# A change to a kernel

A Trainium2 kernel in raw Bass. Each change is traced through the code before it is run; then its result is given, and at the end why.

## The inputs

From the reference program:

~~~python
kernel_name = 'mk_macaron_d1_jaxref_r2_a7ff87'
~~~

The reference program's inputs, by name, type and shape:

~~~text
L0_attn_x: float32 [1, 4096, 1024]
L0_attn_W_in: float32 [2048, 1024]
L0_attn_conv_w: float32 [1024, 4]
L0_attn_conv_b: float32 [1024]
L0_attn_W_xproj: float32 [96, 1024]
L0_attn_W_dt: float32 [1024, 64]
L0_attn_b_dt: float32 [1024]
L0_attn_A_log: float32 [1024, 16]
L0_attn_Dskip: float32 [1024]
L0_attn_W_out: float32 [1024, 1024]
L0_ffn_weight: float32 [1024, 1024]
L0_ffn_bias: float32 [1024]
~~~

## The kernel

This version passes the check below. Parts that the changes do not touch are left out, as marked.

~~~python
from contextlib import ExitStack
import concourse.bass as bass
from concourse import mybir
ALU = mybir.AluOpType
ACT = mybir.ActivationFunctionType
AX_X = mybir.AxisListType.X
F32 = mybir.dt.float32
F16 = mybir.dt.float16
I32 = mybir.dt.int32
RADD = bass.bass_isa.ReduceOp.add
RABSMAX = bass.bass_isa.ReduceOp.absmax
P = 128
L, D = 4096, 1024
NS = 16
R = 64
G = D // P
HALF = 512
# ... lines 18 to 20 left out
T2 = 256
C2 = L // T2
TT2 = T2 // P
# ... lines 24 to 31 left out
def wait(eng, sem, count):
    if isinstance(count, int) and count <= 0:
        return
    eng.wait_ge(sem, count)
def wait_alone(eng, sem, count):
    if not isinstance(count, int):
        eng.wait_ge(sem, 1)
    wait(eng, sem, count)
def row_stats(dve, nc, row, stats, mv, vn, idle, chain, ready, read, k):
    for h in range(2):
        ins = nc.vector.bn_stats(stats[:, 6 * h:6 * h + 6], row[:, h * HALF:(h + 1) * HALF])
# ... lines 43 to 56 left out
def first_pass(nc, sem, ins, tern, wu_all, consts, ident, split_dram, dram):
    with ExitStack() as ctx:
        def sb(name, shape, dt=F32):
            return ctx.enter_context(nc.sbuf_tensor(name, shape, dt))
# ... lines 61 to 69 left out
        x1 = [sb(f"x1_{i}", [P, D]) for i in range(2)]
        xn = [sb(f"xn{i}", [P, D]) for i in range(2)]
        xt = sb("xt", [P, 2, G, P], F16)
        xz = [sb(f"xz{i}", [P, 2, 2, G, T2], F16) for i in range(2)]
# ... lines 74 to 85 left out
        dtu = [late2[:, (2 + i) * T1:(3 + i) * T1] for i in range(2)]
# ... lines 87 to 100 left out
        minus_half = consts["minus_half"]
        def bank(name, shape=(P, HALF)):
# ... lines 103 to 141 left out
        def last(k):
            return isinstance(k, int) and k + 1 >= L // P
# ... lines 144 to 153 left out
        def turned(k, f_on):
            if isinstance(k, int):
                return 0 < k <= L // P
            return f_on
        def had_u(i, j):
            before = i if j else i - 1
            return not isinstance(i, int) or 0 <= before < C1
        ITEMS, PER_STEP = 24, 3
        def w_items(i, j):
            if not isinstance(i, int) or i > 0:
# ... lines 164 to 180 left out
        with nc.Block() as block:
            @block.sync
            def _(sp):
# ... lines 184 to 189 left out
                def load_x(k, b, row):
                    wait_alone(sp, xn_done[0], k - 1)
                    wait_alone(sp, xb_done, k - 1)
                    sp.dma_start(xin[b][:], ins["x"][bass.ds(row, P), :]).then_inc(x_loaded[b], 16)
# ... lines 194 to 216 left out
                def s_stores(d, j, phase):
                    for v, kind, g in s_units(j, phase, "xcy") + s_units_before(j, phase):
                        if kind == "x":
                            wait_alone(sp, s_free[v % 2], d * NU + v // 2 + 1)
                            sp.dma_start(dram["b"][bass.ds(d * 2, 2)].rearrange("h n t -> n h t"),
                                         xdbl[R:R + NS, :].rearrange("n (h t) -> n h t", h=2)).then_inc(b_stored, 16)
                        if kind == "c":
                            wait_alone(sp, s_free[v % 2], d * NU + v // 2 + 1)
                            with nc.allow_non_contiguous_dma(reason="64 bytes a token"):
                                sp.dma_start(dram["ct"][bass.ds(d * T1, T1), :].rearrange("(t p) n -> p t n", p=P),
                                             ct[:]).then_inc(ct_stored, 16)
                        if kind == "y" and g % 2:
                            wait_alone(sp, s_free[v % 2], d * NU + v // 2 + 1)
                            sp.dma_start(dram["y0"][bass.ds(d * T1, T1), (g - 1) * P:(g + 1) * P].rearrange(
                                "(t p) n -> p t n", p=P), y0[g // 2 % 2]).then_inc(y0_stored[g // 2 % 2], 16)
                        if kind == "d":
                            wait_alone(sp, dt_done, d * G + g + 1)
                            wait_alone(sp, dtu_done, d * G + g + 1)
                            for name, tile in (("dt", dt), ("dtu", dtu)):
                                sp.dma_start(dram[name][bass.ds(d * 2, 2), :, g].rearrange("h p t -> p h t"),
                                             tile[g % 2][:].rearrange("p (h t) -> p h t", h=2)
                                             ).then_inc(dt_stored[g % 2], 16)
                def step(i, par, j, f_on, u_on, s_on):
# ... lines 240 to 247 left out
                    if j == 0 and turned(k, f_on):
                        for b in range(2):
                            wait_alone(sp, tr_split[1][b], k)
                        for a in range(2):
                            sp.dma_start(dram["xz"][bass.ds(i * 2, 2), a].rearrange("h p n -> p h n"),
                                         xz[par][:, a].rearrange("p h k t -> p h (k t)")).then_inc(xz_stored[par], 16)
                    if k == 2:
                        sp.wait_ge(const_done, 1)
                        sp.dma_start(dram["hb"], half_bias[:]).then_inc(hb_stored, 16)
                    if f_on:
                        wait_alone(sp, x1_done, k * 2 + 2)
                        sp.dma_start(dram["x1"][bass.ds(k * P, P), :], x1[j % 2][:]).then_inc(x1_stored[j % 2], 16)
# ... lines 260 to 275 left out
            def _(pool):
# ... lines 277 to 288 left out
                def s_work(d, dpar, j, phase):
                    for v, kind, g in s_units_before(j, phase):
# ... lines 291 to 293 left out
                        nc.gpsimd.tensor_tensor(dtu[g % 2], dt[g % 2][:], u[dpar][:, g, :], ALU.mult).then_inc(dtu_done, 1)
                def step(i, par, j, f_on, u_on, s_on):
                    k = (i + 1) * TT1 + j
                    if f_on:
# ... lines 298 to 300 left out
                        if isinstance(k, int) and k == 0:
                            pool.wait_ge(const_done, 1)
                        nc.gpsimd.tensor_tensor(x1[j % 2][:], xin[j % 2][:], half_bias[:], ALU.add).then_inc(xb_done, 1)
# ... lines 304 to 317 left out
            def _(act):
# ... lines 319 to 326 left out
                def u_work(i, g):
# ... lines 328 to 330 left out
                    nc.scalar.activation(up[g % 2][:, 3:3 + T1], p_u[g % 2][:], ACT.Copy,
                                         scale=consts["u_scale"]).then_inc(up_done, 1)
# ... lines 333 to 340 left out
                def s_work(d, j, phase):
                    for v, kind, g in s_units(j, phase, "xd"):
# ... lines 343 to 348 left out
                        if kind == "d":
# ... lines 350 to 352 left out
                            if isinstance(d, int) and d == 0:
# ... lines 354 to 360 left out
                            nc.scalar.activation(ex[g % 2], ex[g % 2], ACT.Exp, scale=-1.0).then_inc(exp_done, 1)
# ... lines 362 to 384 left out
                def step(i, par, j, f_on, u_on, s_on):
# ... lines 386 to 403 left out
                    if f_on:
                        normalise(1, x1[j % 2][:], k)
# ... lines 406 to 421 left out
            def _(dve):
# ... lines 423 to 443 left out
                def s_work(d, dpar, j, phase):
                    for v, kind, g in s_units(j, phase, "cy") + s_units_before(j, phase):
# ... lines 446 to 451 left out
                        if kind == "y":
                            wait(dve, s_full[v % 2], d * NU + v // 2 + 1)
                            wait(dve, y0_stored[g // 2 % 2], (d * 2 + g // 4) * 16)
                            if isinstance(d, int) and d == 0:
# ... lines 456 to 475 left out
                def link(ins_):
                    steps[0] += 1
                    ins_.then_inc(w_small, 1)
# ... lines 479 to 482 left out
                def prologue():
# ... lines 484 to 486 left out
                    for h in range(4):
                        dve.wait_ge(ffn_loaded[h], 16)
                        ins_ = nc.vector.tensor_reduce(part[:, 3, h:h + 1], ffn_stage[:, h * 2 * D:(h + 1) * 2 * D], AX_X,
                                                       ALU.add, apply_absolute_value=True)
                    link(ins_)
# ... lines 492 to 496 left out
                    nc.vector.tensor_scalar(consts["ffn_scale"], tmp[:, 3, 0:1], 0.5 / XS, None, ALU.mult)
# ... lines 498 to 508 left out
                def factor(m):
# ... lines 510 to 514 left out
                    if m == 0:
                        link(nc.vector.tensor_scalar(consts["u_scale"], tmp[:, 0, 1:2], 1.0 / (WS * XS), None, ALU.mult))
                    if m == 1:
                        link(nc.vector.tensor_scalar(consts["half_z"], tmp[:, 1, 1:2], 0.5 / (WS * XS), None, ALU.mult))
                    if m == 2:
                        link(nc.vector.tensor_scalar(consts["out_scale"], tmp[:, 2, 1:2], consts["half_z"], 1.0 / WS,
# ... lines 521 to 540 left out
                def step(i, par, j, f_on, u_on, s_on):
# ... lines 542 to 554 left out
                    if f_on:
                        wait(dve, xb_done, k + 1)
                        for h in range(2):
                            wait(dve, ffn_full, k * 2 + h + 1)
                            nc.vector.scalar_tensor_tensor(out=x1[j % 2][:, h * HALF:(h + 1) * HALF], in0=p_ffn[h][:],
                                                           scalar=consts["ffn_scale"],
                                                           in1=x1[j % 2][:, h * HALF:(h + 1) * HALF],
                                                           op0=ALU.mult, op1=ALU.add).then_inc(x1_done, 1)
                        wait(dve, x1_done, k * 2 + 2)
                        row_stats(dve, nc, x1[j % 2], stats[1], mv[1], vn[1], small[:, 41:42], ln_chain[1], stats_ready[1],
# ... lines 565 to 581 left out
            def _(pe):
# ... lines 583 to 594 left out
                def ffn(k):
                    wait(pe, x1_done, k * 2)
                    for h in range(2):
                        for g in range(G):
                            if h == 0 and g % 2 == 0 and isinstance(k, int) and k == 0:
# ... lines 600 to 602 left out
                            for a in range(2):
                                mm = nc.tensor.matmul(p_ffn[h][:], xt[:, a, g, :], tern[:, g, h * HALF:(h + 1) * HALF],
# ... lines 605 to 616 left out
                def s_work(d, dpar, j, phase):
                    for v, kind, g in s_units(j, phase):
                        wait(pe, s_free[v % 2], d * NU + v // 2)
                        ps = p_s[v % 2]
                        if kind == "x":
                            if isinstance(d, int) and d == 0:
# ... lines 623 to 644 left out
                def step(i, par, j, f_on, u_on, s_on):
                    k = (i + 1) * TT1 + j
                    if turned(k, f_on):
                        turn(1, k - 1)
                    if f_on:
                        ffn(k)
                    if s_on:
                        s_work(i - 1, 1 - par, j, 0)
                    if u_on:
                        if j == 0:
                            for b in range(2):
                                wait(pe, tr_split[1][b], i * TT1 + TT1)
                            if isinstance(i, int) and i == 0:
                                pe.wait_ge(w_item_done, 8)
                        u_product(i, par, 2 * j)
                    if s_on:
                        s_work(i - 1, 1 - par, j, 1)
                    if f_on and not last(k):
                        turn(0, k + 1)
                    if u_on:
                        u_product(i, par, 2 * j + 1)
                    if s_on:
                        s_work(i - 1, 1 - par, j, 2)
                        s_work(i - 1, 1 - par, j, 3)
                drive(pe, step, prologue)
def second_pass(nc, sem, ins, tern, consts, ident, split_dram, dram, out):
    with ExitStack() as ctx:
        def sb(name, shape, dt=F32):
            return ctx.enter_context(nc.sbuf_tensor(name, shape, dt))
        wz = sb("wz", [P, 2, G, D], F16)
        wo = sb("wo", [P, 2, G, D], F16)
        neg_a = sb("neg_a", [P, G, NS])
# ... lines 677 to 684 stand in the diff
        dbu = [sb(f"dbu{i}", [P, G, T2]) for i in range(2)]
        h = [sb(f"h{i}", [P, G, T2]) for i in range(2)]
        y = [[sb(f"y{i}{t}", [P, D]) for t in range(TT2)] for i in range(2)]
        xz = sb("xz_2", [P, 2, G, T2], F16)
        x1 = [sb(f"x1_2{t}", [P, D]) for t in range(TT2)]
        q = [sb(f"q{i}", [P, HALF]) for i in range(2 * TT2)]
# ... lines 691 to 697 stand in the diff
        stats, mv, vn, sn = small[:, 0:12], small[:, 12:14], small[:, 14:16], small[:, 16:18]
        gs = [small[:, 20 + 8 * t:28 + 8 * t] for t in range(TT2)]
        def banks(name, n, shape=(P, HALF)):
            return [ctx.enter_context(nc.psum_tensor(f"{name}{i}", list(shape), F32)) for i in range(n)]
        p_da = banks("p_da", 2)
        p_ht = banks("p_ht", TT2, (P, D))
        p_g = banks("p_g", 2)
        const_loaded, a_done = (sem(n) for n in ("const_loaded2", "a_done"))
# ... lines 706 to 713 stand in the diff
        b_loaded = [sem(f"b2_loaded{i}") for i in range(2)]
        xz_loaded = sem("xz2_loaded")
        x1_loaded = [sem(f"x1_2_loaded{t}") for t in range(TT2)]
        da_done, dbu_done, scan_done, carry_done = (sem(n) for n in ("da_done", "dbu_done", "scan_done", "carry_done"))
        ht_full = [sem(f"ht_full{t}") for t in range(TT2)]
        y_added = [sem(f"y_added{t}") for t in range(TT2)]
        g_full = [sem(f"g_full{i}") for i in range(2)]
        g_free = [sem(f"g_free{i}") for i in range(2)]
        th_done, gate_done = sem("th_done"), sem("gate_done")
        tok_chain, tok_scale, y_scaled, hi_done = (sem(n) for n in ("tok_chain", "tok_scale", "y_scaled", "hi2_done"))
        abs_summed = sem("y_abs_summed")
        minus_set, hi_taken = sem("minus_ident_set"), sem("hi2_taken")
# ... lines 726 to 732 stand in the diff
               14: [("f", 0, 1)], 15: [("n", 1, 0), ("n", 1, 1)]}
        ZED = {2: [("z", 0, 0)], 3: [("z", 0, 1)], 11: [("z", 1, 0)], 12: [("z", 1, 1)]}
        HALVES = {("t", 0): 0, ("t", 1): 2, ("n", 0): 4, ("n", 1): 6}
        def halves_before(i, n):
            return [(j, kind, t) for on, j, kind, t in
                    ((flags(i)[1] and n == 5, i, "t", 0), (flags(i)[1] and n == 8, i, "t", 1),
                     (flags(i)[1] and n == 11, i, "n", 0), (flags(i)[0] and n == 0, i - 1, "n", 1)) if on]
        PARTED = tuple(range(1, NS))
        Y2_FIRST, MERGE = 2, NS
        Y_SUM, Y2_SUM = (1, 3, 5, 7, 9, 11, 13, MERGE, 15), (4, 6, 8, 10, 12, 14)
        SUMMED = tuple(n for n in PARTED if n != Y2_FIRST)
        def summed(c, n):
            if n in Y_SUM:
                return y_summed[c % 2], (c // 2 * len(Y_SUM) + Y_SUM.index(n) + 1) * 16
            return y2_summed, (c * len(Y2_SUM) + Y2_SUM.index(n) + 1) * 16
        def part_of(c, n):
            return c * len(SUMMED) + SUMMED.index(n)
        def flags(i):
            if isinstance(i, int):
                return 2 <= i, 1 <= i <= C2, i < C2
            return True, True, True
        def sequence(i):
            return [(n, *unit) for n in range(NS) for on, table in zip(flags(i), (FFN, OUT, ZED)) if on
                    for unit in table.get(n, [])]
        def base(i):
            if isinstance(i, int) and i < 2:
                return i * 2
            if isinstance(i, int) and i == C2 + 1:
                return base(C2) + 8
            return (i - 2) * 10 + 11
        def place(i, kind, t, x):
            at = [u[1:] for u in sequence(i)].index((kind, t, x))
            return at % 2, base(i) + at // 2
        def more(i):
            return not (isinstance(i, int) and i >= C2 - 1)
        def edge(i):
            return not (isinstance(i, int) and i + 2 >= C2)
        def drive(eng, body, prologue):
            prologue()
            for i in range(C2 + 2):
                body(i, i % 2)
        with nc.Block() as block:
            @block.sync
            def _(sp):
                def load_scan(c, par):
                    for t in range(TT2):
                        wait(sp, y_added[t], (c - 1) * NS)
                    with nc.allow_non_contiguous_dma(reason="64 bytes a token"):
# ... lines 781 to 795 stand in the diff
                        wait_alone(sp, g_full[b], m + 1)
                    for t in range(TT2):
                        sp.dma_start(y[par][t][:], dram["y0"][bass.ds(c * T2 + t * P, P), :]).then_inc(y_loaded[par], 16)
                def load_b(c, n):
                    wait_alone(sp, dbu_done, c * NS + n - NB)
                    s = n // NB % 2
                    sp.dma_start(bb[s][:].rearrange("p n t -> p (n t)"),
                                 dram["b"].rearrange("c n t -> c (n t)")[bass.ds(c, 1), n * T2:(n + NB) * T2]
                                 .to_broadcast([P, NB * T2])).then_inc(b_loaded[s], 16)
                def load_xz(c):
                    if not (isinstance(c, int) and c == 0):
                        b, m = place(c - 1, "z", 1, 1)
                        wait_alone(sp, g_full[b], m + 1)
                    for a in range(2):
                        sp.dma_start(xz[:, a].rearrange("p k t -> p (k t)"),
                                     dram["xz"][bass.ds(c, 1), a].rearrange("c p n -> p (c n)")).then_inc(xz_loaded, 16)
# ... lines 812 to 819 stand in the diff
                    if not (isinstance(c, int) and c < 2):
                        sp.wait_ge(edge_arg, 1)
                    with nc.allow_non_contiguous_dma(reason="a column"):
                        sp.dma_start(edge_dt[:, 0, :], dram["dt"][bass.ds(c, 1)].rearrange(
                            "c p g t -> p (c g) t")[:, :, 0]).then_inc(edge_loaded, 16)
                def load_w(k):
                    sp.dma_start((wz, wo)[k][:].rearrange("p a k m -> p (a k m)"), split_dram[k]).then_inc(w_loaded[k], 16)
                def prologue():
                    with nc.allow_non_contiguous_dma(reason="constants"):
                        sp.dma_start(neg_a[:], ins["A_log"].rearrange("(g p) n -> p g n", p=P)).then_inc(const_loaded, 16)
                    for f in range(2):
                        load_dt(0, 2 * f)
                        load_dt(0, 2 * f + 1)
                        load_dtu(0, f)
                    load_scan(0, 0)
                    load_b(0, 0)
                    load_edge(1)
                    load_y(0, 0)
                    load_xz(0)
# ... lines 839 to 845 stand in the diff
                        if z_on and n % NB == 0:
                            if n + NB < NS:
                                load_b(i, n + NB)
                            elif more(i):
                                load_b(i + 1, 0)
                        if isinstance(i, int) and i == 0 and n in (0, 5):
                            load_w(n // 5)
                        if z_on and more(i) and n == 2:
                            load_scan(i + 1, 1 - par)
                        if z_on and edge(i) and n == 6:
# ... lines 856 to 867 stand in the diff
                        if z_on and more(i) and n == 9:
                            load_y(i + 1, 1 - par)
# ... lines 870 to 877 stand in the diff
                    wait(pool, edge_loaded, c * 16)
                    nc.gpsimd.tensor_tensor(factor[par][:], edge_dt[:].to_broadcast([P, NS, G]),
                                            neg_a[:].rearrange("p g n -> p n g"), ALU.mult).then_inc(edge_arg, 1)
                def prologue():
                    nc.gpsimd.memset(carry[:], 0.0).then_inc(carry_set, 1)
                    pool.wait_ge(a_done, 2)
                    pool.wait_ge(carry_set, 1)
                    edge_argument(1, 1)
                def times_b(i, par, n):
                    if n % NB == 0:
# ... lines 888 to 897 stand in the diff
                    wait(pool, carry_done, (i - 1) * NS + n + 1)
                    nc.gpsimd.tensor_tensor(state[:, :, 0], state[:, :, 0], carry[:, n, :], ALU.add).then_inc(dbu_done, 1)
                def keep(c, cpar, n):
                    wait(pool, scan_done, c * (NS * 4) + n * 4 + 4)
                    if n == 0 and not (isinstance(c, int) and c == C2 - 1):
                        wait(pool, edge_done, c + 1)
                    nc.gpsimd.tensor_tensor(carry[:, n, :], h[n % 2][:, :, T2 - 1], factor[1 - cpar][:, n, :],
                                            ALU.mult).then_inc(carry_done, 1)
                def add_part(c, cpar, n):
                    into, sums, done = (y[cpar][1], Y_SUM, y_summed[cpar]) if n in Y_SUM else (y2, Y2_SUM, y2_summed)
                    wait(pool, y_added[1], c * NS + n + 1)
                    if sums.index(n):
                        wait(pool, *summed(c, sums[sums.index(n) - 1]))
                    pool.dma_start(into[:], part[part_of(c, n) % 3][:], accum_op=ALU.add).then_inc(done, 16)
                def merge(c, cpar):
                    wait(pool, *summed(c, Y2_SUM[-1]))
                    wait(pool, *summed(c, Y_SUM[Y_SUM.index(MERGE) - 1]))
                    pool.dma_start(y[cpar][1][:], y2[:], accum_op=ALU.add).then_inc(y_summed[cpar], 16)
                def gate(c, cpar, t):
                    wait(pool, y_added[t], c * NS + NS)
                    if t:
                        wait(pool, *summed(c, Y_SUM[-1]))
                    for x in range(2):
                        b, m = place(c, "z", t, x)
                        wait(pool, g_free[b], m + 1)
                        half = y[cpar][t][:, x * HALF:(x + 1) * HALF]
                        nc.gpsimd.tensor_tensor(half, q[2 * t + x][:], half, ALU.mult).then_inc(gate_done, 1)
                def add_bias(c, t):
                    wait(pool, xn_done, c * TT2 + t + 1)
                    pool.dma_start(x1[t][:], dram["hb"], accum_op=ALU.add).then_inc(xb_done[t], 16)
                def body(i, par):
                    e_on, c_on, z_on = flags(i)
                    for n in range(NS):
                        if z_on:
                            if n >= 2:
                                keep(i, par, n - 2)
                            elif c_on:
# ... lines 935 to 937 left out
                                edge_argument(i + 2, par)
                            if n - 3 in SUMMED:
                                add_part(i, par, n - 3)
                        if e_on and n == 0:
                            add_bias(i - 2, 1)
                        if c_on:
                            if n in (0, 1, 3):
                                add_part(i - 1, 1 - par, {0: 13, 1: 14, 3: 15}[n])
                            if n in (2, 5):
                                gate(i - 1, 1 - par, n // 5)
                            if n == 2:
                                merge(i - 1, 1 - par)
                            if n in (10, 13):
                                row_scale(pool, nc, vn, consts["minus_half"], sn, stats_ready, pow_done, scale_ready,
                                          xn_done, (i - 1) * TT2 + n // 13)
                            if n == 12:
                                add_bias(i - 1, 0)
                drive(pool, body, prologue)
            @block.scalar
            def _(act):
                def prologue():
                    act.wait_ge(const_loaded, 16)
                    nc.scalar.activation(neg_a[:], neg_a[:], ACT.Exp).then_inc(a_done, 1)
                    act.wait_ge(a_done, 1)
                    nc.scalar.mul(neg_a[:], neg_a[:], -1.0).then_inc(a_done, 1)
                    act.wait_ge(a_done, 2)
                    act.wait_ge(da_zeroed, 4)
                    edge_decays(0, 1, 1)
                def edge_decays(m, par, count):
                    wait(act, edge_arg, m + count)
# ... lines 968 to 979 stand in the diff
                    if n == PARTED[0]:
                        wait(act, ct_loaded[par], (i - par) * 8 + 16)
                    if n == Y2_FIRST:
                        into = y2
                        if i:
                            wait(act, *summed(i - 1, MERGE))
                    else:
                        k = part_of(i, n)
                        into = part[k % 3]
                        if k >= 3:
                            wait(act, *summed((k - 3) // len(SUMMED), SUMMED[(k - 3) % len(SUMMED)]))
                    wait(act, ht_full[1], i * NS + n + 1)
                    nc.scalar.activation(into[:], p_ht[1][:], ACT.Copy, scale=ct[par][:, 1, n:n + 1]
                                         ).then_inc(y_added[1], 1)
                def tanh(i, t, x):
                    b, m = place(i, "z", t, x)
                    wait(act, g_full[b], m + 1)
                    wait(act, gate_done, (i - 1) * 4 + 2 * t + 2)
                    nc.scalar.activation(q[2 * t + x][:], p_g[b][:], ACT.Tanh, scale=consts["half_z"]).then_inc(th_done, 1)
                def high(i, kind, t):
                    for x in range(2):
                        b, m = place(i, kind, t, x)
                        wait(act, g_full[b], m + 1)
                        nc.scalar.activation(tokt[:, 0, 4 * x:4 * x + 4, :], p_g[b][:].rearrange("p (g t) -> p g t", g=4),
                                             ACT.Copy).then_inc(hi_done, 1)
                def low(i, kind, t):
                    for x in range(2):
                        b, m = place(i, kind, t, x)
                        wait(act, hi_taken, (i - 1) * 8 + HALVES[kind, t] + x + 1)
                        nc.scalar.activation(tokt[:, 1, 4 * x:4 * x + 4, :], p_g[b][:].rearrange("p (g t) -> p g t", g=4),
                                             ACT.Copy).then_inc(g_free[b], 1)
                def mean_abs(i, c, cpar, t):
                    wait(act, gate_done, c * 4 + 2 * t + 2)
                    wait(act, abs_summed, c * TT2 + t)
                    if t == 0 and not (isinstance(i, int) and i == 1):
                        wait(act, xn_done, c * TT2)
                        b, m = place(i - 1, "n", 1, 1)
# ... lines 1017 to 1019 left out
                def scale_y(c, cpar, t):
                    wait(act, tok_scale, c * TT2 + t + 1)
                    nc.scalar.activation(y[cpar][t][:], y[cpar][t][:], ACT.Copy, scale=gs[t][:, 3:4]).then_inc(y_scaled, 1)
                def normalise(i, c, t):
                    wait(act, scale_ready, c * TT2 + t + 1)
                    wait(act, abs_summed, c * TT2 + TT2)
                    if not (isinstance(i, int) and i == 1 and t == 0):
                        b, m = place(i if t else i - 1, "n", 1 - t, 1)
                        wait(act, g_full[b], m + 1)
                    nc.scalar.activation(xn[:], x1[t][:], ACT.Identity, bias=sn[:, 1:2], scale=sn[:, 0:1]).then_inc(xn_done, 1)
                def body(i, par):
                    e_on, c_on, z_on = flags(i)
                    c = i - 1
                    for n in range(NS):
                        for unit in halves_before(i, n):
                            low(*unit)
                        if z_on:
                            decays(i, par, n, (0, 1))
                        if c_on and n == 10:
                            normalise(i, c, 0)
                        if z_on and n in (3, 4, 12, 13):
                            tanh(i, n // 12, n - 3 if n < 12 else n - 12)
                        if z_on:
# ... lines 1043 to 1047 left out
                        if c_on and n == 0:
                            part_state(i - 1, 1 - par, NS - 1)
                        if c_on:
# ... lines 1051 to 1062 left out
            def _(dve):
                def prologue():
                    for b in range(2):
                        for k in range(2):
                            nc.vector.memset(p_da[b][:, k * T2:k * T2 + 1], 0.0).then_inc(da_zeroed, 1)
                    dve.wait_ge(da_zeroed, 4)
                    nc.vector.tensor_scalar(minus_ident[:], ident[:], -1.0, None, ALU.mult).then_inc(minus_set, 1)
                def scans(i, n, half):
                    if half == 0:
                        wait(dve, dbu_done, i * NS + n + 1)
                        wait(dve, carry_done, i * NS + n - 1)
                    for p in range(2 * half, 2 * half + 2):
                        wait(dve, da_done, i * (NS * 4) + n * 4 + p + 1)
                        nc.vector.tensor_tensor_scan(h[n % 2][:, 2 * p:2 * p + 2, :].rearrange("p g t -> p (g t)"), p_da[p % 2][:],
                                                     dbu[n % 2][:, 2 * p:2 * p + 2, :].rearrange("p g t -> p (g t)"),
                                                     0.0, ALU.mult, ALU.add).then_inc(scan_done, 1)
                def add_state(c, par, n, t):
                    if t and n in PARTED:
                        return
                    if n == 0:
                        wait(dve, y_loaded[par], (c - par) * 16 + 32)
                        wait(dve, ct_loaded[par], (c - par) * 8 + 16)
                    else:
                        wait(dve, y_added[t], c * NS + n)
                    wait(dve, ht_full[t], c * NS + n + 1)
                    nc.vector.scalar_tensor_tensor(out=y[par][t][:], in0=p_ht[t][:], scalar=ct[par][:, t, n:n + 1],
                                                   in1=y[par][t][:], op0=ALU.mult, op1=ALU.add).then_inc(y_added[t], 1)
                def add_state_before(i, par, n, t):
                    if n and flags(i)[2]:
                        add_state(i, par, n - 1, t)
                    if n == 0 and flags(i)[1]:
                        add_state(i - 1, 1 - par, NS - 1, t)
                def silu_part(i, t, x):
                    b, m = place(i, "z", t, x)
                    wait(dve, th_done, i * 4 + 2 * t + x + 1)
                    nc.vector.scalar_tensor_tensor(out=q[2 * t + x][:], in0=q[2 * t + x][:], scalar=1.0, in1=p_g[b][:],
                                                   op0=ALU.add, op1=ALU.mult).then_inc(g_free[b], 1)
                def add_product(i, t, x):
                    b, m = place(i, "o", t, x)
                    wait(dve, g_full[b], m + 1)
                    if x == 0:
                        wait(dve, x1_loaded[t], (i - 1) * 16 + 16)
                        wait(dve, tok_scale, (i - 1) * TT2 + t + 1)
                    half = x1[t][:, x * HALF:(x + 1) * HALF]
                    nc.vector.scalar_tensor_tensor(out=half, in0=p_g[b][:], scalar=gs[t][:, 4:5], in1=half,
                                                   op0=ALU.mult, op1=ALU.add).then_inc(g_free[b], 1)
# ... lines 1109 to 1119 stand in the diff
                    wait(dve, abs_summed, c * TT2 + t + 1)
                    nc.vector.tensor_scalar(gs[t][:, 0:1], gs[t][:, 0:1], TINY, None, ALU.max).then_inc(tok_chain, 1)
                    wait(dve, tok_chain, k + 1)
                    nc.vector.tensor_scalar(gs[t][:, 1:2].bitcast(I32), gs[t][:, 0:1].bitcast(I32), EXPONENT, None,
                                            ALU.bitwise_and).then_inc(tok_chain, 1)
                    wait(dve, tok_chain, k + 2)
                    nc.vector.reciprocal(gs[t][:, 2:3], gs[t][:, 1:2]).then_inc(tok_chain, 1)
                    nc.vector.tensor_scalar(gs[t][:, 4:5], gs[t][:, 1:2], consts["out_scale"], 1.0 / YS, ALU.mult, ALU.mult)
                    wait(dve, tok_chain, k + 3)
                    nc.vector.tensor_scalar(gs[t][:, 3:4], gs[t][:, 2:3], YS, None, ALU.mult).then_inc(tok_scale, 1)
                def body(i, par):
                    e_on, c_on, z_on = flags(i)
                    for n in range(NS):
                        if z_on:
                            scans(i, n, 0)
                            if n in (3, 4, 12, 13):
                                silu_part(i, n // 12, n - 3 if n < 12 else n - 12)
                        if c_on and n in (3, 6):
                            token_scale(i - 1, 1 - par, n // 6)
                        add_state_before(i, par, n, 0)
                        if c_on and n in (7, 10):
                            add_product(i, n // 10, 1)
                        if z_on:
                            scans(i, n, 1)
                        add_state_before(i, par, n, 1)
                        if c_on and n in (6, 9):
                            add_product(i, n // 9, 0)
                        if e_on and n in (1, 2):
                            finish(i, i - 2, 1, n - 1)
                        if c_on and n in (14, 15):
                            finish(i, i - 1, 0, n - 14)
                        if c_on:
                            if n in (8, 11):
                                t = n // 11
                                for x in range(2):
                                    b, m = place(i, "o", t, x)
                                    wait(dve, g_free[b], m + 1)
                                row_stats(dve, nc, x1[t], stats, mv, vn, small[:, 40:41], ln_chain, stats_ready,
                                          scale_ready, (i - 1) * TT2 + t)
                drive(dve, body, prologue)
            @block.tensor
            def _(pe):
                def turn_state(c, n):
                    wait(pe, scan_done, c * (NS * 4) + n * 4 + 4)
                    for t in range(TT2):
# ... lines 1165 to 1168 left out
                def unit(i, par, kind, t, x):
                    b, m = place(i, kind, t, x)
                    wait(pe, g_free[b], m)
                    cols = slice(x * HALF, (x + 1) * HALF)
                    n = 0
                    if kind in "tn":
                        if kind == "t":
                            src = y[1 - par][t]
                            wait(pe, y_scaled, (i - 1) * TT2 + t + 1)
                        else:
                            src = xn
                            wait(pe, xn_done, (i - 1) * TT2 + t + 1)
                        for k in range(4):
                            g = 4 * x + k
                            mm = nc.tensor.matmul(p_g[b][:, k * P:(k + 1) * P], src[:, g * P:(g + 1) * P], ident[:],
                                                  start=(k == 0), stop=(k == 3), is_transpose=True)
                    if kind == "f":
                        for a in range(2):
                            wait_evac(i - t, "n", t, a)
                        for g in range(G):
                            for a in range(2):
                                mm = nc.tensor.matmul(p_g[b][:], tokt[:, a, g, :], tern[:, g, cols],
                                                      start=(n == 0), stop=(n == 2 * G - 1))
                                n += 1
                    if kind == "o":
                        for a in range(2):
                            wait_evac(i, "t", t, a)
                        if isinstance(i, int) and i == 1:
                            pe.wait_ge(w_loaded[1], 16)
                        for g in range(G):
                            for ta, wa in ((0, 0), (0, 1), (1, 0)):
                                mm = nc.tensor.matmul(p_g[b][:], tokt[:, ta, g, :], wo[:, wa, g, cols],
                                                      start=(n == 0), stop=(n == 3 * G - 1))
                                n += 1
                    if kind == "z":
                        wait(pe, xz_loaded, i * 32 + 32)
                        if isinstance(i, int) and i == 0:
                            pe.wait_ge(w_loaded[0], 16)
                        for g in range(G):
                            for xa, wa in ((0, 0), (0, 1), (1, 0)):
                                mm = nc.tensor.matmul(p_g[b][:], xz[:, xa, g, t * P:(t + 1) * P], wz[:, wa, g, cols],
# ... lines 1210 to 1212 left out
                def take_high(i, kind, t):
                    if isinstance(i, int) and i == 1:
                        pe.wait_ge(minus_set, 1)
                    for x in range(2):
                        b, m = place(i, kind, t, x)
                        wait(pe, hi_done, (i - 1) * 8 + HALVES[kind, t] + x + 1)
                        nc.tensor.matmul(p_g[b][:], minus_ident[:], tokt[:, 0, 4 * x:4 * x + 4, :],
                                         start=False, stop=True, skip_group_check=True).then_inc(hi_taken, 1)
                def wait_evac(i, kind, t, a):
                    b, m = place(i, kind, t, a)
                    wait(pe, g_free[b], m + 1)
                def body(i, par):
                    e_on, c_on, z_on = flags(i)
                    seq = sequence(i)
                    for n in range(NS):
                        for half in halves_before(i, n):
                            take_high(*half)
                        if n and z_on:
                            turn_state(i, n - 1)
                        if n == 0 and c_on:
# ... lines 1233 to 1237 left out
def macaron_block(nc, ins, out):
    dram = {
        "x1": nc.dram_tensor("x1_scratch", [L, D], F32, kind="Internal").ap(),
        "xz": nc.dram_tensor("xz_scratch", [C2, 2, P, G * T2], F16, kind="Internal").ap(),
        "y0": nc.dram_tensor("y0_scratch", [L, D], F32, kind="Internal").ap(),
        "dt": nc.dram_tensor("dt_scratch", [C2, P, G, T2], F32, kind="Internal").ap(),
        "dtu": nc.dram_tensor("dtu_scratch", [C2, P, G, T2], F32, kind="Internal").ap(),
        "b": nc.dram_tensor("b_scratch", [C2, NS, T2], F32, kind="Internal").ap(),
        "hb": nc.dram_tensor("half_bias_scratch", [P, D], F32, kind="Internal").ap(),
        "ct": nc.dram_tensor("ct_scratch", [L, NS], F32, kind="Internal").ap(),
    }
    split = [nc.dram_tensor(f"{n}_split", [P, 2 * G * D], F16, kind="Internal").ap() for n in ("wz", "wo")]
    with ExitStack() as ctx:
        def sem(name):
            return ctx.enter_context(nc.semaphore(name))
        tern = ctx.enter_context(nc.sbuf_tensor("tern", [P, G, D], F16))
        ident = ctx.enter_context(nc.sbuf_tensor("ident", [P, P], F32))
        c = ctx.enter_context(nc.sbuf_tensor("consts", [P, 8], F32))
        consts = {n: c[:, k:k + 1] for k, n in enumerate(("ffn_scale", "u_scale", "half_z", "out_scale", "minus_half"))}
        with nc.sbuf_tensor("wu", [P, 2, G, D], F16) as wu_t:
            first_pass(nc, sem, ins, tern, wu_t[:], consts, ident, split, dram)
        second_pass(nc, sem, ins, tern, consts, ident, split, dram, out)
# ... lines 1260 to 1276 left out
~~~

## The check

Each version is built for the chip and then run in the instruction-level simulator with its race detector on. The run must end, and the outputs must be finite and agree with the reference within bounds. A version can fail by a data race, a semaphore race, a deadlock, NaN or inf, wrong values, a read of memory that it has not written, or a refusal by the build. The simulator fills memory that was never written with NaN and refuses most reads of bytes that still belong to an earlier tile.

## Change 1, to the kernel above

~~~diff
--- before.py
+++ after.py
@@ -677,8 +677,9 @@
         carry = sb("carry", [P, NS, G])
         edge_dt = sb("edge_dt", [P, 1, G])
         factor = [sb(f"carry_factor{i}", [P, NS, G]) for i in range(2)]
-        dt = sb("dt_", [P, G, T2])
-        dtu = sb("dtu_", [P, G, T2])
+        NR = 6
+        dt = [sb(f"dt_{k}", [P, 2, T2]) for k in range(NR)]
+        dtu = [sb(f"dtu_{k}", [P, G // 2, T2]) for k in range(3)]
         ct = [sb(f"ct_{i}", [P, TT2, NS]) for i in range(2)]
         NB = 2
         bb = [sb(f"bb{i}", [P, NB, T2]) for i in range(2)]
@@ -691,7 +692,6 @@
         tokt = sb("tokt", [P, 2, G, P], F16)
         minus_ident = sb("minus_ident", [P, P], F16)
         xn = sb("xn_2", [P, D])
-        o = [sb(f"o{i}", [P, HALF]) for i in range(2)]
         y2 = sb("y2", [P, D])
         part = [sb(f"y_part{i}", [P, D]) for i in range(3)]
         small = sb("small2", [P, 48])
@@ -706,8 +706,8 @@
         w_loaded = [sem("wz_loaded"), sem("wo_loaded")]
         carry_set, da_zeroed, product_done = sem("carry_set"), sem("da_zeroed"), sem("product_done")
         edge_loaded, edge_arg, edge_done = sem("edge_loaded"), sem("edge_arg"), sem("edge_done")
-        dt_loaded = [sem(f"dt2_pair_loaded{p}") for p in range(G // 2)]
-        dtu_loaded = [sem(f"dtu2_half_loaded{f}") for f in range(2)]
+        dt_loaded = [sem(f"dt2_pair_loaded{k}") for k in range(NR)]
+        dtu_loaded = [sem(f"dtu2_half_loaded{k}") for k in range(3)]
         ct_loaded = [sem(f"ct2_loaded{i}") for i in range(2)]
         y_summed, y2_summed = [sem(f"y{i}_part_summed") for i in range(2)], sem("y2_part_summed")
         y_loaded = [sem(f"y2_loaded{i}") for i in range(2)]
@@ -726,7 +726,7 @@
         ln_chain, stats_ready, pow_done, scale_ready, xn_done = (
             sem(n) for n in ("ln2_chain", "stats2_ready", "pow2_done", "scale2_ready", "xn2_done"))
         xb_done = [sem(f"x1_bias_added{t}") for t in range(TT2)]
-        o_stored = [sem(f"o_stored{i}") for i in range(2)]
+        o_stored = [[sem(f"o_stored{t}{x}") for x in range(2)] for t in range(TT2)]
         FFN = {0: [("f", 1, 0)], 1: [("f", 1, 1)]}
         OUT = {4: [("t", 0, 0), ("t", 0, 1)], 5: [("o", 0, 0)], 6: [("o", 0, 1)], 7: [("t", 1, 0), ("t", 1, 1)],
                8: [("o", 1, 0)], 9: [("o", 1, 1)], 10: [("n", 0, 0), ("n", 0, 1)], 13: [("f", 0, 0)],
@@ -781,15 +781,17 @@
                         sp.dma_start(ct[par][:], dram["ct"][bass.ds(c * T2, T2), :].rearrange("(t p) n -> p t n", p=P)
                                      ).then_inc(ct_loaded[par], 16)
                 def load_dtu(c, f):
-                    if not (isinstance(c, int) and c == 0):
-                        wait_alone(sp, product_done, ((c - 1) * NS + NS - 1) * 2 + f + 1)
-                    sp.dma_start(dtu[:, 4 * f:4 * f + 4, :], dram["dtu"][bass.ds(c, 1), :, 4 * f:4 * f + 4].rearrange(
-                        "c p g t -> p (c g) t")).then_inc(dtu_loaded[f], 16)
+                    k = 2 * c + f
+                    if k >= 3:
+                        wait(sp, product_done, ((k - 3) // 2 * NS + NS - 1) * 2 + (k - 3) % 2 + 1)
+                    sp.dma_start(dtu[k % 3][:], dram["dtu"][bass.ds(c, 1), :, 4 * f:4 * f + 4].rearrange(
+                        "c p g t -> p (c g) t")).then_inc(dtu_loaded[k % 3], 16)
                 def load_dt(c, p):
-                    if not (isinstance(c, int) and c == 0):
-                        wait_alone(sp, da_done, (c - 1) * (NS * 4) + (NS - 1) * 4 + p + 1)
-                    sp.dma_start(dt[:, 2 * p:2 * p + 2, :], dram["dt"][bass.ds(c, 1), :, 2 * p:2 * p + 2].rearrange(
-                        "c p g t -> p (c g) t")).then_inc(dt_loaded[p], 16)
+                    k = 4 * c + p
+                    if k >= NR:
+                        wait(sp, da_done, ((k - NR) // 4 * NS + NS - 1) * 4 + (k - NR) % 4 + 1)
+                    sp.dma_start(dt[k % NR][:], dram["dt"][bass.ds(c, 1), :, 2 * p:2 * p + 2].rearrange(
+                        "c p g t -> p (c g) t")).then_inc(dt_loaded[k % NR], 16)
                 def load_y(c, par):
                     if not (isinstance(c, int) and c < 2):
                         b, m = place(c - 1, "t", 1, 1)
@@ -812,8 +814,7 @@
                 def load_x1(c, t):
                     if c:
                         for x in range(2):
-                            b, m = place(c + t, "f", t, x)
-                            wait(sp, g_free[b], m + 1)
+                            wait(sp, o_stored[t][x], c * 16)
                     sp.dma_start(x1[t][:], dram["x1"][bass.ds(c * T2 + t * P, P), :]).then_inc(x1_loaded[t], 16)
                 def load_edge(c):
                     wait_alone(sp, edge_arg, c - 1)
@@ -839,7 +840,8 @@
                 def store(c, t, x):
                     b, m = place(c + 1 + t, "f", t, x)
                     wait(sp, g_free[b], m + 1)
-                    sp.dma_start(out[bass.ds(c * T2 + t * P, P), x * HALF:(x + 1) * HALF], o[x][:]).then_inc(o_stored[x], 16)
+                    sp.dma_start(out[bass.ds(c * T2 + t * P, P), x * HALF:(x + 1) * HALF],
+                                 x1[t][:, x * HALF:(x + 1) * HALF]).then_inc(o_stored[t][x], 16)
                 def body(i, par):
                     e_on, c_on, z_on = flags(i)
                     for n in range(NS):
@@ -856,12 +858,15 @@
                             load_edge(i + 2)
                         if e_on and n in (1, 2, 3):
                             store(i - 2, *{1: (0, 1), 2: (1, 0), 3: (1, 1)}[n])
-                        if c_on and n in (1, 7):
+                        if c_on and n in (3, 7):
                             load_x1(i - 1, n // 7)
+                        if z_on and more(i) and n == 11:
+                            load_dtu(i + 1, 0)
+                            for p in range(NR - 4):
+                                load_dt(i + 1, p)
                         if z_on and more(i) and n == 15:
-                            for f in range(2):
-                                load_dtu(i + 1, f)
-                            for p in range(G // 2):
+                            load_dtu(i + 1, 1)
+                            for p in range(NR - 4, 4):
                                 load_dt(i + 1, p)
                         if c_on and n == 15:
                             store(i - 1, 0, 0)
@@ -870,8 +875,9 @@
                         if z_on and more(i) and n == 14:
                             load_xz(i + 1)
                 drive(sp, body, prologue)
-                for x in range(2):
-                    sp.wait_ge(o_stored[x], 16 * C2 * TT2)
+                for t in range(TT2):
+                    for x in range(2):
+                        sp.wait_ge(o_stored[t][x], 16 * C2)
             @block.gpsimd
             def _(pool):
                 def edge_argument(c, par):
@@ -888,10 +894,11 @@
                         wait(pool, b_loaded[n // NB % 2], (i * (NS // NB // 2) + n // NB // 2 + 1) * 16)
                     state = dbu[n % 2]
                     for f in range(2):
+                        k = 2 * i + f
                         if n == 0:
-                            wait(pool, dtu_loaded[f], i * 16 + 16)
+                            wait(pool, dtu_loaded[k % 3], (k // 3 + 1) * 16)
                         wait(pool, scan_done, i * (NS * 4) + (n - 2) * 4 + 2 * f + 2)
-                        nc.gpsimd.tensor_tensor(state[:, 4 * f:4 * f + 4, :], dtu[:, 4 * f:4 * f + 4, :],
+                        nc.gpsimd.tensor_tensor(state[:, 4 * f:4 * f + 4, :], dtu[k % 3][:],
                                                 bb[n // NB % 2][:, n % NB:n % NB + 1, :].to_broadcast([P, G // 2, T2]),
                                                 ALU.mult).then_inc(product_done, 1)
                     wait(pool, product_done, (i * NS + n + 1) * 2)
@@ -968,12 +975,13 @@
                     nc.scalar.activation(factor[par][:], factor[par][:], ACT.Exp).then_inc(edge_done, 1)
                 def decays(i, par, n, pairs):
                     for p in pairs:
+                        m = 4 * i + p
                         if n == 0:
-                            wait(act, dt_loaded[p], i * 16 + 16)
+                            wait(act, dt_loaded[m % NR], (m // NR + 1) * 16)
                         wait(act, scan_done, i * (NS * 4) + n * 4 + p - 1)
                         for k in range(2):
                             g = 2 * p + k
-                            ins_ = nc.scalar.activation(p_da[p % 2][:, k * T2 + 1:(k + 1) * T2], dt[:, g, 1:], ACT.Exp,
+                            ins_ = nc.scalar.activation(p_da[p % 2][:, k * T2 + 1:(k + 1) * T2], dt[m % NR][:, k, 1:], ACT.Exp,
                                                         scale=neg_a[:, g, n:n + 1])
                         ins_.then_inc(da_done, 1)
                 def part_state(i, par, n):
@@ -1109,11 +1117,10 @@
                 def finish(i, c, t, x):
                     b, m = place(i, "f", t, x)
                     wait(dve, g_full[b], m + 1)
-                    wait(dve, o_stored[x], (c * TT2 + t) * 16)
                     if x == 0:
                         wait(dve, xb_done[t], (c + 1) * 16)
-                    nc.vector.scalar_tensor_tensor(out=o[x][:], in0=p_g[b][:], scalar=consts["ffn_scale"],
-                                                   in1=x1[t][:, x * HALF:(x + 1) * HALF],
+                    half = x1[t][:, x * HALF:(x + 1) * HALF]
+                    nc.vector.scalar_tensor_tensor(out=half, in0=p_g[b][:], scalar=consts["ffn_scale"], in1=half,
                                                    op0=ALU.mult, op1=ALU.add).then_inc(g_free[b], 1)
                 def token_scale(c, cpar, t):
                     k = (c * TT2 + t) * 3
~~~

### Trace

1. The hunks, in order.
   - `dt` becomes six tiles [P,2,256]. `dtu` becomes three tiles [P,4,256].
   - `o` (two tiles of [P,512]) goes.
   - `dt_loaded` grows from 4 to 6 semaphores and `dtu_loaded` from 2 to 3. `o_stored` becomes a 2x2 grid over t and x.
   - `load_dtu` and `load_dt` use ring indices k with waits on `product_done` and `da_done`.
   - `load_x1` waits on `o_stored[t][x]` in place of `g_free`. `store` reads `x1[t]`.
   - In the `body` of sync, the first `load_x1` moves from n=1 to n=3, and some ring loads move to n=11.
   - The closing waits become 16*C2 for each of four semaphores.
   - `times_b` and `decays` use ring slots. `finish` writes `x1[t]` in place and loses its `o_stored` wait.

2. Space, in bytes per partition. The declarations of `second_pass` are all printed.
   - `wz` and `wo` 65536, `neg_a` 512, `carry` 512, `edge_dt` 32, `factor` 1024: 67616.
   - `ct` 256 and `bb` 4096: 71968. `dbu`, `h` and `y` at 16384 each: 121120.
   - `xz`, `x1` and `q` at 8192 each: 145696. `tokt` 4096, `minus_ident` 256, `xn` 4096, `y2` 4096: 158240.
   - `part` 12288 and `small` 192: 170720.
   - The outer `tern` 16384, `ident` 512 and `consts` 32: 187648. `wu` is released before this pass.
   - New `dt` 6*2048 = 12288 and `dtu` 3*4096 = 12288: 212224.
   - The SBUF page of the Trainium skill gives about 208 KiB usable, which is about 212,800. The total fits with about 600 bytes left, and every size is a multiple of 32. It is close, but under.

3. Semaphores: +2, +1 and +2 make five more. The second pass then declares about 63 in all. The first pass's list is left out, so its total cannot be formed; the growth is small.

4. Does the `dt` ring overwrite a tile in use? `k = 4 * c + p`, and the wait is `((k - NR) // 4 * NS + NS - 1) * 4 + (k - NR) % 4 + 1`.
   - Prologue: k=0..3 into slots 0..3, no wait. At i=0, n=11: k=4,5 into slots 4,5, never used before. At i=0, n=15: k=6 waits for (0+15)*4+0+1 = 61, the increment of chunk 0, pair 0, n=15, which is the last read of slot 0. k=7 waits for 62.
   - At i=1, n=11: k=8 goes to slot 2, whose previous user is k=2. The wait is 63, chunk 0 pair 2. k=9 waits for 64.
   - Last, c=15, k=63: k-6=57, chunk 14 pair 1, wait (14*16+15)*4+2 = 958. `decays` increments once per pair after its second activation, in pair order 0..3 on one FIFO engine, so 958 is exactly that use.

5. Do the reads find their own load? `decays` waits for `dt_loaded[m % NR]` at `(m // NR + 1) * 16`. m=4 gives slot 4, 16; m=6 gives slot 0, 32; m=63 gives slot 3, 176, and slot 3 is loaded by k=3,9,...,63, which is eleven loads. Could two loads on one semaphore be in flight? Load k+6 follows the last read of k, and that read follows the wait for load k, so no. The operand `dt[m % NR][:, k, 1:]` is the former `g = 2 * p + k` column, 255 elements.

6. The `dtu` ring. k=0,1 come in the prologue and k=2 at i=0, n=11 into an unused slot.
   - k=3 (c=1, f=1) at n=15 waits for (0+15)*2+0+1 = 31: chunk 0, f=0, n=15.
   - k=4 at i=1, n=11 waits for 32, chunk 0's f=1. k=31 has k-3=28, chunk 14, f=0: 479.
   - `times_b` increments `product_done` per f in that order. Its load wait `(k // 3 + 1) * 16` gives 32 for k=3, the second load of slot 0. Each half is awaited at n=0, before its own first read. The GpSimd completion increment fires when all eight cores are done, so the release is complete.

7. Can sync block too early? At n=11 the loads need only chunk i-1's last uses, all behind work at hand. At n=15 they need pairs 0,1 and f=0 of chunk i, n=15. Those consumers need scans and carries of the current chunk, and `load_b(i, 14)` was issued at n=12. The earlier text waited there for all pairs, so the new wait asks for less. `store(i - 1, 0, 0)` still follows it. No cycle appears.

8. The in-place `finish`: who still reads `x1[t]` when it is written? `normalise` reads it and increments `xn_done`. `add_bias` waits for `xn_done`, then accumulates `hb` and raises `xb_done[t]`; `finish` with x=0 waits for that. x=1 comes later on the same engine, behind that wait. The row statistics lie before `normalise` through `stats_ready` and `scale_ready`. Both halves are thus final before being replaced. Output and `in1` are the same fp32 elements, while `in0` is the single PSUM input; an exact overlay has no offset, and `scalar_tensor_tensor` here has two tensor sources, so no split-port mode is involved.

9. Does `store` see the result? It waits for `g_free[b]` at m+1, the increment attached to that `finish`. The x=1 `finish` writes the other 512 columns while x=0 is stored, so the two are disjoint. The removed `o_stored` wait protected only `o`.

10. The reload. `load_x1(c, t)` waits for both `o_stored[t][x]` at c*16.
    - At c=1, t=0, i=2, n=3: `store(0, 0, 0)` was issued at i=1, n=15, and `store(0, 0, 1)` at i=2, n=1. At t=1, n=7: its stores went out at n=2 and n=3.
    - All precede the wait in sync's program, so no self-deadlock. At c=15 the count is 240, after stores 0..14.
    - With n=1 the t=0 load would also have come after its store; n=3 only delays it. `add_product` asks for t=0 at n=6 and t=1 at n=9, after `x1_loaded` counts of (i-1)*16+16. The stores at n=2,3 need `finish` at Vector n=1,2, before its n=6 wait.
    - Reusing one `o_stored` semaphore is ordered, since the reload's wait stands between two stores.

11. The tail: i=17 has `e_on` and issues `store(15, ...)` for (0,1), (1,0), (1,1); (0,0) came at i=16. Each of the four receives 16 stores, 256, equal to `16 * C2`.

12. Weighing. Ring indices, increments and releases agree on first, middle and last trips. The riskiest new access is `finish` overwriting `x1[t]` and its reload; `wait(dve, xb_done[t], (c + 1) * 16)` and `wait(sp, o_stored[t][x], c * 16)` close it. What remains is the narrow space margin of about 600 bytes and the unseen first-pass semaphore count. The forecast is a pass.

Verdict before the run: it passes the check (chance of passing: 89 in 100).

### Result

The version passed the check. It also gave the right result on a Trainium2 chip.

## Why change 1 passed

A near version failed with a semaphore race:

~~~text
SemaphoreRace: SP (I-9973) waits for semaphore $234 o_stored1 >= 16, which can be met by SP (I-9961) (incremented it to 16) and also by SP (I-9970) (incremented it to 32): on hardware the wait may pass after either.
~~~

From that version to this one:

~~~diff
--- before.py
+++ after.py
@@ -727,5 +727,5 @@
             sem(n) for n in ("ln2_chain", "stats2_ready", "pow2_done", "scale2_ready", "xn2_done"))
         xb_done = [sem(f"x1_bias_added{t}") for t in range(TT2)]
-        o_stored = [sem(f"o_stored{i}") for i in range(2)]
+        o_stored = [[sem(f"o_stored{t}{x}") for x in range(2)] for t in range(TT2)]
         FFN = {0: [("f", 1, 0)], 1: [("f", 1, 1)]}
         OUT = {4: [("t", 0, 0), ("t", 0, 1)], 5: [("o", 0, 0)], 6: [("o", 0, 1)], 7: [("t", 1, 0), ("t", 1, 1)],
@@ -815,5 +815,5 @@
                     if c:
                         for x in range(2):
-                            wait(sp, o_stored[x], ((c - 1) * TT2 + t + 1) * 16)
+                            wait(sp, o_stored[t][x], c * 16)
                     sp.dma_start(x1[t][:], dram["x1"][bass.ds(c * T2 + t * P, P), :]).then_inc(x1_loaded[t], 16)
                 def load_edge(c):
@@ -842,5 +842,5 @@
                     wait(sp, g_free[b], m + 1)
                     sp.dma_start(out[bass.ds(c * T2 + t * P, P), x * HALF:(x + 1) * HALF],
-                                 x1[t][:, x * HALF:(x + 1) * HALF]).then_inc(o_stored[x], 16)
+                                 x1[t][:, x * HALF:(x + 1) * HALF]).then_inc(o_stored[t][x], 16)
                 def body(i, par):
                     e_on, c_on, z_on = flags(i)
@@ -876,6 +876,7 @@
                             load_xz(i + 1)
                 drive(sp, body, prologue)
-                for x in range(2):
-                    sp.wait_ge(o_stored[x], 16 * C2 * TT2)
+                for t in range(TT2):
+                    for x in range(2):
+                        sp.wait_ge(o_stored[t][x], 16 * C2)
             @block.gpsimd
             def _(pool):
~~~

`finish` now overwrites `x1[t]`, and `store` sends it out by DMA. In this version the reload of `x1[t]` waits until both half stores have landed. The easiest place to break is that wait in `load_x1`.

In sync's order for i=2, `store(0, 0, 1)` goes out at n=1, `store(0, 1, 0)` at n=2 and `store(0, 1, 1)` at n=3. `load_x1(1, 0)` follows. In the near version both t shared `o_stored[x]`, and this reload waited for `((c - 1) * TT2 + t + 1) * 16` = 16. By then a second store on `o_stored1` had been issued, bringing it to 32. The message names exactly those counts. The two incrementing instructions are likely `store(0, 0, 1)` and `store(0, 1, 1)`.

The rule behind the message: an increment that a wait did not count, and that could meet the wait in place of a counted one, must be ordered after the wait or after the increments that the wait counted. The Trainium skill's DMA page gives the chip's reason: with two DMAs in flight on one semaphore, the later one's early engine completions can fill the count.

With `o_stored[t][x]`, the wait `c * 16` = 16 has one store behind it. The next store on that semaphore comes only after this wait, in sync's own order. The original was safe differently: `finish` waited for `(c * TT2 + t) * 16` before refilling `o[x]`, and `load_x1` waited on `g_free`, since the stores did not read `x1`.

The trace in hindsight. Step 10 decided it: "the reload's wait stands between two stores" is the reason each of the four semaphores has at most one store in flight, and the near version's failure confirms that this matters. It did not ask what one semaphore per x would do, which is the contrast the message shows. Step 9 says too much in "The removed `o_stored` wait protected only `o`": before the change, that wait in `finish` also kept the next store on `o_stored[x]` from being issued before the previous one had landed. The verdict stands, because the reload's wait does that work on each of the four semaphores. The recount gives 212224 bytes, about 600 below the usable space of about 212,800, and waits of 61, 958, 31, 479, 240 and 256. The result settles two open doubts: the space margin in step 2 and the unseen semaphore total in step 3. Step 4's pair order 0..3 rested partly on left-out lines, because only `decays(i, par, n, (0, 1))` is printed.

To carry over. When a DMA store starts reading a buffer that is later reloaded, list the stores issued on its semaphore before the reload's wait, and check that every store that the wait does not count is ordered after the wait or after the stores that it counts.
